# Attention loop reordered across TensorE, ScalarE and VectorE: output projection split into two accumulating halves, x2n transposes delayed one trip, exps regrouped

A Trainium2 kernel in raw Bass, reviewed for correctness before it was run.

## The reference

~~~python
import numpy as np
import jax
import jax.numpy as jnp
def _softmax(x, axis=-1):
    return jax.nn.softmax(x, axis=axis)
def _gelu(x):
    return jax.nn.gelu(x, approximate=True)
def _silu(x):
    return jax.nn.silu(x)
def _sigmoid(x):
    return jax.nn.sigmoid(x)
def _layernorm(x, axis=-1, eps=1e-05):
    m = jnp.mean(x, axis=axis, keepdims=True)
    v = jnp.var(x, axis=axis, keepdims=True)
    return (x - m) / jnp.sqrt(v + eps)
def _scatter_add(tgt, idx, src, axis=0):
    return tgt.at[idx].add(src)
def _segment_sum(src, seg, n):
    return jax.ops.segment_sum(src, seg, n)
kernel_name = 'mk_xattn_ffn_d1_seqx_r4_265f0b'
def setup_inputs(seed: int=0):
    np.random.seed(seed)
    _w = jnp.asarray
    def _rec_inputs():
        import jax
        import jax.numpy as jnp
        _rk = jax.random.key(seed)
        x = 7.22e-05 + 1 * jax.random.normal(jax.random.fold_in(_rk, 1), (8, 112, 512), jnp.float32)
        _lenS = 112 - jax.random.randint(jax.random.fold_in(_rk, 7), (8,), 0, max(1, 112 // 4) + 1, jnp.int32)
        _lenS2 = 375 - jax.random.randint(jax.random.fold_in(_rk, 8), (8,), 0, max(1, 375 // 4) + 1, jnp.int32)
        _ctx_512P = jax.random.normal(jax.random.fold_in(_rk, 11), (8, 16, 128), jnp.float32)
        _ctx_512c = jax.random.dirichlet(jax.random.fold_in(_rk, 511), 0.3 * jnp.ones((16,), jnp.float32), (8, 375))
        _ctx_512t = jnp.einsum('bsk,bkd->bsd', _ctx_512c, _ctx_512P)
        _ctx_512t = _ctx_512t * jax.lax.rsqrt(jnp.mean(jnp.square(_ctx_512t)) + 1e-12) * 0.953939
        ctx_512 = -0.000514642 + 1.00011 * (_ctx_512t + 0.3 * jax.random.normal(jax.random.fold_in(_rk, 611), (8, 375, 128), jnp.float32))
        return (x, ctx_512)
    x, ctx_512 = _rec_inputs()
    def _L0_xattn_setup():
        import jax, jax.numpy as jnp
        import numpy as np
        B, S, H, NH, L = (2, 512, 512, 16, 128)
        HD = H // NH
        key = jax.random.key(seed)
        k1, k2, k3, k4, k5 = jax.random.split(key, 5)
        scale = 0.02
        return {'q': jax.random.normal(k1, (B, S, H), dtype=jnp.float32), 'latent_kv': jax.random.normal(k2, (B, S, L), dtype=jnp.float32), 'Wq': jax.random.normal(k3, (H, H), dtype=jnp.float32) * scale, 'Wkv_expand': jax.random.normal(k4, (2 * H, L), dtype=jnp.float32) * scale, 'Wout': jax.random.normal(k5, (H, H), dtype=jnp.float32) * scale}
    _L0_xattn_all = _L0_xattn_setup()
    _L0_xattn_in = {k: v for k, v in _L0_xattn_all.items() if k in ('Wq', 'Wkv_expand', 'Wout')}
    del _L0_xattn_all
    def _L0_ffn_setup():
        import jax, jax.numpy as jnp
        import numpy as np
        TOP_K = 2
        key = jax.random.key(seed)
        ks = jax.random.split(key, 6)
        B, S, H, F, E = (1, 512, 512, 352, 8)
        Fs = 2 * F
        std = jnp.float32(0.02)
        return {'hidden_states': jax.random.normal(ks[0], (B, S, H), jnp.float32), 'gate_weight': jax.random.normal(ks[1], (E, H), jnp.float32) * std, 'gate_up_weights': jax.random.normal(ks[2], (E, 2 * F, H), jnp.float32) * std, 'down_weights': jax.random.normal(ks[3], (E, H, F), jnp.float32) * std, 'shared_gate_up': jax.random.normal(ks[4], (2 * Fs, H), jnp.float32) * std, 'shared_down': jax.random.normal(ks[5], (H, Fs), jnp.float32) * std}
    _L0_ffn_all = _L0_ffn_setup()
    _L0_ffn_in = {k: v for k, v in _L0_ffn_all.items() if k in ('gate_weight', 'gate_up_weights', 'down_weights', 'shared_gate_up', 'shared_down')}
    del _L0_ffn_all
    return {'x': x, 'ctx_512': ctx_512, 'L0_xattn_Wq': _L0_xattn_in['Wq'], 'L0_xattn_Wkv_expand': _L0_xattn_in['Wkv_expand'], 'L0_xattn_Wout': _L0_xattn_in['Wout'], 'L0_ffn_gate_weight': _L0_ffn_in['gate_weight'], 'L0_ffn_gate_up_weights': _L0_ffn_in['gate_up_weights'], 'L0_ffn_down_weights': _L0_ffn_in['down_weights'], 'L0_ffn_shared_gate_up': _L0_ffn_in['shared_gate_up'], 'L0_ffn_shared_down': _L0_ffn_in['shared_down']}
def reference(x, ctx_512, L0_xattn_Wq, L0_xattn_Wkv_expand, L0_xattn_Wout, L0_ffn_gate_weight, L0_ffn_gate_up_weights, L0_ffn_down_weights, L0_ffn_shared_gate_up, L0_ffn_shared_down):
    import jax
    import jax.numpy as jnp
    def _L0_xattn_ref(q, latent_kv, Wq, Wkv_expand, Wout):
        import jax, jax.numpy as jnp
        import numpy as np
        B, S, H, NH, L = (2, 512, 512, 16, 128)
        HD = H // NH
        b, sq, _ = q.shape
        sk = latent_kv.shape[1]
        qp = q @ Wq.T
        kv = latent_kv @ Wkv_expand.T
        k, v = jnp.split(kv, 2, axis=-1)
        qh = qp.reshape(b, sq, NH, HD).transpose(0, 2, 1, 3)
        kh = k.reshape(b, sk, NH, HD).transpose(0, 2, 1, 3)
        vh = v.reshape(b, sk, NH, HD).transpose(0, 2, 1, 3)
        inv_sqrt_d = 1.0 / jnp.sqrt(jnp.float32(HD))
        scores = jnp.einsum('bhqd,bhkd->bhqk', qh, kh) * inv_sqrt_d
        causal = jnp.tril(jnp.ones((sq, sk), dtype=bool))
        scores = jnp.where(causal, scores, jnp.finfo(scores.dtype).min)
        attn = jax.nn.softmax(scores, axis=-1)
        out = jnp.einsum('bhqk,bhkd->bhqd', attn, vh)
        out = out.transpose(0, 2, 1, 3).reshape(b, sq, H)
        return out @ Wout.T
    def _L0_ffn_ref(hidden_states, gate_weight, gate_up_weights, down_weights, shared_gate_up, shared_down):
        import jax, jax.numpy as jnp
        import numpy as np
        TOP_K = 2
        B, S, H = hidden_states.shape
        E, twoF, _ = gate_up_weights.shape
        F = twoF // 2
        T = B * S
        x = hidden_states.reshape(T, H)
        logits = x @ gate_weight.T
        scores = jax.nn.softmax(logits, axis=-1)
        topk_w, topk_idx = jax.lax.top_k(scores, TOP_K)
        combine = jnp.zeros((T, E), x.dtype).at[jnp.arange(T)[:, None], topk_idx].add(topk_w)
        gu = jnp.einsum('th,efh->tef', x, gate_up_weights)
        act = jax.nn.silu(gu[..., :F]) * gu[..., F:]
        y = jnp.einsum('tef,te,ehf->th', act, combine, down_weights)
        Fs = shared_gate_up.shape[0] // 2
        sgu = x @ shared_gate_up.T
        sact = jax.nn.silu(sgu[:, :Fs]) * sgu[:, Fs:]
        y = y + sact @ shared_down.T
        return y.reshape(B, S, H)
    x = x + _L0_xattn_ref(_layernorm(x, axis=-1), ctx_512, L0_xattn_Wq, L0_xattn_Wkv_expand, L0_xattn_Wout)
    x = x + _L0_ffn_ref(_layernorm(x, axis=-1), L0_ffn_gate_weight, L0_ffn_gate_up_weights, L0_ffn_down_weights, L0_ffn_shared_gate_up, L0_ffn_shared_down)
    return x
_drawn_inputs = setup_inputs
def setup_inputs(seed=0):
    import zlib
    import numpy as np
    out = dict(_drawn_inputs(seed))
    spreads = {}
    factors = {'L0_xattn_Wq': 8.0,
     'L0_ffn_gate_weight': 5.505,
     'L0_ffn_gate_up_weights': 4.622,
     'L0_ffn_down_weights': 4.645,
     'L0_ffn_shared_gate_up': 3.661,
     'L0_ffn_shared_down': 3.662}
    for name, (base, spread) in spreads.items():
        noise = np.random.default_rng([zlib.crc32(name.encode()), seed]).standard_normal(out[name].shape)
        drawn = base * np.exp(spread * noise) if base else spread * noise
        out[name] = jnp.asarray(drawn.astype(out[name].dtype))
    for name, factor in factors.items():
        out[name] = (out[name] * factor).astype(out[name].dtype)
    return out
~~~

## The kernel before

This version passed the check below.

~~~python
import numpy as np
import concourse.bass as bass
from concourse import mybir
from concourse.alu_op_type import AluOpType as ALU
ACT = mybir.ActivationFunctionType
F32 = mybir.dt.float32
U32 = mybir.dt.uint32
I32 = mybir.dt.int32
F32R = mybir.dt.float32r
AX = mybir.AxisListType
P = 128
LN_EPS = 1e-5
MASKED = -3.0e38
class SbufMap:
    def __init__(self, nc):
        self.nc = nc
        self.at = -(-nc.sbuf_base // 32) * 32
    def region(self, nbytes):
        start, self.at = self.at, self.at + -(-nbytes // 32) * 32
        assert self.at <= self.nc.sbuf_usable_end, self.at
        return start
    def tensor(self, name, shape, dtype=F32):
        return self.inside([self.region(4 * int(np.prod(shape[1:]))), None], name, shape, dtype)
    def inside(self, cursor, name, shape, dtype=F32):
        nbytes = -(-4 * int(np.prod(shape[1:])) // 32) * 32
        t = self.nc.alloc_sbuf_tensor_at(name, shape, dtype, offset=cursor[0])
        cursor[0] += nbytes
        assert cursor[1] is None or cursor[0] <= cursor[1], name
        return t
def build(nc, x, ctxT, wqT, wkvT, woT, gateT, guT, dnT, sguT, sdnT, out):
    NB, SQ, H = x.shape
    L = ctxT.shape[0]
    C = H // P
    HD = 32
    NH = H // HD
    R = P // HD
    E = guT.shape[0]
    F = dnT.shape[1]
    FS = sdnT.shape[0]
    T = NB * SQ
    TOPK = 2
    NT = (TOPK * T + E * (P - 1)) // P
    FK = [(k, min(P, F - k)) for k in range(0, F, P)]
    FSK = [(k, min(P, FS - k)) for k in range(0, FS, P)]
    NQ = 4
    TQ = T // NQ
    BQ = NB // NQ
    SCALE = float(np.float32(1.0) / np.sqrt(np.float32(HD)))
    assert L == P and NT == 21 and NB == 8 and R == 4 and TQ == BQ * SQ
    m = SbufMap(nc)
    GU, DN = C * 2 * F, len(FK) * H
    w_exp_at = m.region(4 * E * (GU + DN))
    w_gu = nc.alloc_sbuf_tensor_at("w_gu", [P, E * GU], F32, offset=w_exp_at)
    w_dn = nc.alloc_sbuf_tensor_at("w_dn", [P, E * DN], F32, offset=w_exp_at + 4 * E * GU)
    w_shared_at = m.region(4 * (C * 2 * FS + len(FSK) * H))
    shared = [w_shared_at, m.at]
    w_sgu = m.inside(shared, "w_sgu", [P, C, 2 * FS])
    att2 = list(shared)
    w_sdn = m.inside(shared, "w_sdn", [P, len(FSK), H])
    xres = m.tensor("xres", [SQ, NB, H])
    x2nT_at = m.region(4 * C * T)
    x2nT = nc.alloc_sbuf_tensor_at("x2nT", [P, C, T], F32, offset=x2nT_at)
    ident = m.tensor("ident", [P, P])
    w_gate = m.tensor("w_gate", [P, C, E])
    small = [m.at, nc.sbuf_usable_end]
    BLK = 4
    NBLK = NB // BLK
    W = BLK * SQ
    att = [w_exp_at, w_shared_at]
    def loaded_and_split(name, shape):
        at = att[0]
        raw = m.inside(att, name, shape)
        lo = nc.alloc_sbuf_tensor_at(name + "_lo", shape, F32R, offset=at)
        return raw, (m.inside(att, name + "_hi", shape, F32R), lo)
    w_q, w_q2 = loaded_and_split("w_q", [P, C, H])
    w_kv, w_kv2 = loaded_and_split("w_kv", [P, 2 * H])
    w_o, w_o2 = loaded_and_split("w_o", [P, C, H])
    ctx, ctx2 = loaded_and_split("ctx", [P, NB, SQ])
    mask = m.inside(att, "mask", [SQ, C, SQ])
    xn = [m.inside(att, f"xn{i}", [SQ, H]) for i in range(2)]
    xnT = (m.inside(att, "xnT_hi", [P, C, W], F32R), m.inside(att, "xnT_lo", [P, C, W], F32R))
    qT = [m.inside(att, f"qT{i}", [P, C, W]) for i in range(NBLK)]
    kT = [m.inside(att, f"kT{i}", [P, C, W]) for i in range(NBLK)]
    v_sb = m.inside(att, "v_sb", [SQ, H])
    score = [m.inside(att2, f"score{r}", [SQ, C, SQ]) for r in range(R)]
    prob = [m.inside(att, f"prob{r}", [SQ, C, SQ]) for r in range(R)]
    probT = [m.inside(att, f"probT{r}", [SQ, C, SQ]) for r in range(R)]
    oT = (m.inside(att2, "oT_hi", [P, C, SQ], F32R), m.inside(att2, "oT_lo", [P, C, SQ], F32R))
    keep = [att[0], w_shared_at]
    keep_from = keep[0]
    x2n = m.inside(keep, "x2n", [SQ, H])
    x2n_all = m.inside(keep, "x2n_all", [SQ, NB, H])
    loop = [x2nT_at, x2nT_at + 4 * C * T]
    xsT = m.inside(loop, "xsT", [P, C, P])
    silu_e = m.inside(loop, "silu_e", [P, F])
    act_e = m.inside(loop, "act_e", [P, F])
    actT_e = m.inside(loop, "actT_e", [P, len(FK), P])
    y_sb = m.inside(loop, "y_sb", [P, H])
    gath = [w_shared_at, m.at]
    y_tok = m.inside(gath, "y_tok", [SQ, NB, TOPK, H])
    sb = lambda name, shape, dtype=F32: m.inside(small, name, shape, dtype)
    silu_s = [sb(f"silu_s{i}", [P, TQ]) for i in range(2)]
    actT_s = sb("actT_s", [P, len(FSK), TQ])
    xs_in = sb("xs_in", [P, H])
    zeros = xs_in
    negmax = sb("negmax", [SQ, R, C])
    rowsum = sb("rowsum", [SQ, R, C])
    rrow = sb("rrow", [SQ, R, C])
    bn1, mv1, var1, rstd1 = (sb(n, [SQ, NB, k]) for n, k in (("bn1", 6), ("mv1", 2), ("var1", 1), ("rstd1", 1)))
    bn2, mv2, var2, rstd2 = (sb(n, [SQ, NB, k]) for n, k in (("bn2", 6), ("mv2", 2), ("var2", 1), ("rstd2", 1)))
    minus_half = sb("minus_half", [SQ, 1])
    sb = lambda name, shape, dtype=F32: m.inside(keep, name, shape, dtype)
    tri = sb("tri", [SQ, SQ])
    ones = sb("ones", [SQ, P])
    down8 = sb("down8", [SQ, NB, E])
    below = sb("below", [P, E, E])
    thresh = sb("thresh", [P, E, T // P])
    tile_no = sb("tile_no", [1, NT, E])
    rt = lambda name: sb(name, [SQ, NB, E])
    logit, pexp, prb, eq, cand, oh1, oh2, prb2 = (rt(n) for n in "logit pexp prb eq cand oh1 oh2 prb2".split())
    rv = lambda name: sb(name, [SQ, NB])
    lmax, lsum, lrec, first1, first2 = (rv(n) for n in "lmax lsum lrec first1 first2".split())
    topw = m.inside(small, "topw", [SQ, TOPK, NB])
    picked = sb("picked", [SQ, NB + 1, E])
    before = sb("before", [SQ, NB + 1, E])
    count = sb("count", [P, E])
    overs = sb("over", [P, E, T // P])
    tiles = sb("tiles", [P, E])
    tilesb = sb("tilesb", [P, E, E])
    base = sb("base", [P, E])
    slot = rt("slot")
    slot1 = rt("slot1")
    slot2 = rt("slot2")
    slot_i = m.inside(small, "slot_i", [SQ, TOPK, NB], U32)
    started = sb("started", [1, NT, E])
    eid_f = sb("eid_f", [1, NT])
    eid = m.inside(small, "eid", [1, NT], I32)
    bank = [nc.alloc_psum_tensor(f"bank{i}", [P, 512], F32) for i in range(8)]
    S = bank[0:4]
    A, B, CC, D = bank[4:8]
    xs_dram = nc.dram_tensor("xs_dram", [NT * P, H], F32, kind="Internal")
    ys_dram = nc.dram_tensor("ys_dram", [NT * P, H], F32, kind="Internal")
    names = (
        "x0 xrest wq wkv wo wgate ctx sgu sdnw we "
        "const zt sel zero "
        "ctx_hi ctx_lo wkv_hi wkv_lo wq_hi wq_lo wo_hi wo_lo "
        "bs1 st1 rs1a rs1b xn T1 xnT_hi xnT_lo Q QT K KT V Vs "
        "S ms mask exp rr prob PT probT O oT_hi oT_lo "
        "op x1 bs2 st2 rs2a rs2b x2n cp T2 x2T "
        "lg rt rtc lexp trip rank pos scat "
        "sg ssil sact sdn sres "
        "xin Tx xsT eg esil eact Ta aT edn ey yst fin out").split()
    s = {n: nc.alloc_semaphore(f"s_{n}") for n in names}
    s_gat = [nc.alloc_semaphore(f"s_gat{b}") for b in range(NB)]
    def chunked(b, n=H):
        return b[0:SQ, 0:n]
    def wait_alone(eng, sem, value):
        eng.wait_ge(sem, value)
        eng.nop(nofuse=True)
    with nc.Block() as block:
        @block.sync
        def _(sp):
            sp.dma_start(ctx[:, :, :], ctxT[:, :, 0:SQ]).then_inc(s["ctx"], 16)
            sp.dma_start(xres[:, 0, :], x[0]).then_inc(s["x0"], 16)
            sp.dma_start(w_kv[:, :], wkvT).then_inc(s["wkv"], 16)
            sp.dma_start(xres[:, 1:NB, :], x[1:NB].rearrange("b q d -> q b d")).then_inc(s["xrest"], 16)
            sp.dma_start(w_q[:, :, :], wqT.rearrange("(c p) d -> p c d", p=P)).then_inc(s["wq"], 16)
            sp.dma_start(w_o[:, :, :], woT.rearrange("(c p) d -> p c d", p=P)).then_inc(s["wo"], 16)
            sp.dma_start(w_gate[:, :, :], gateT).then_inc(s["wgate"], 16)
            sp.wait_ge(s["zt"], 1)
            sp.dma_start(xs_dram[:, :].rearrange("(n p) d -> p n d", p=P),
                         zeros[:, :].unsqueeze(1).to_broadcast([P, NT, H])).then_inc(s["zero"], 16)
            sp.dma_start(w_sgu[:, :, :], sguT).then_inc(s["sgu"], 16)
            def load_gu(e, sem):
                sp.dma_start(w_gu[:, e * GU:(e + 1) * GU], guT[e].rearrange("p c f -> p (c f)")).then_inc(sem, 16)
            def load_dn(e, sem):
                k2 = F // P * P
                at = w_dn[:, e * DN:(e + 1) * DN].rearrange("p (k d) -> p k d", d=H)
                sp.dma_start(at[:, 0:k2 // P, :],
                             dnT[e, 0:k2, :].rearrange("(k p) d -> p k d", p=P)).then_inc(sem, 16)
                sp.dma_start(at[0:F - k2, k2 // P, :], dnT[e, k2:F, :]).then_inc(sem, 16)
            n_early = sum(w_exp_at + 4 * (E * GU + (e + 1) * DN) <= keep_from for e in range(E))
            sp.wait_ge(s["op"], NB)
            whole = FS // P * P
            sp.dma_start(w_sdn[:, 0:whole // P, :],
                         sdnT[0:whole, :].rearrange("(k p) d -> p k d", p=P)).then_inc(s["sdnw"], 16)
            sp.dma_start(w_sdn[0:FS - whole, whole // P, :], sdnT[whole:FS, :]).then_inc(s["sdnw"], 16)
            for e in range(E):
                load_gu(e, s["we"])
            for e in range(n_early):
                load_dn(e, s["we"])
            sp.wait_ge(s["pos"], 3)
            sp.wait_ge(s["scat"], 16 * TOPK * NB)
            for e in range(n_early, E):
                load_dn(e, s["we"])
            def load_x(i):
                sp.dma_start(xs_in[:, :], xs_dram[bass.ds(i * P, P), :]).then_inc(s["xin"], 16)
            def store_y(i):
                sp.dma_start(ys_dram[bass.ds(i * P, P), :], y_sb[:, :]).then_inc(s["yst"], 16)
            load_x(0)
            sp.wait_ge(s["Tx"], 1)
            load_x(1)
            with sp.Fori(1, NT - 1) as i:
                sp.wait_ge(s["Tx"], i + 1)
                load_x(i + 1)
                sp.wait_ge(s["ey"], i)
                store_y(i - 1)
            for i in (NT - 2, NT - 1):
                sp.wait_ge(s["ey"], i + 1)
                store_y(i)
            for b in range(NB):
                sp.wait_ge(s["fin"], b + 1)
                sp.dma_start(out[b], xres[:, b, :]).then_inc(s["out"], 16)
            sp.wait_ge(s["out"], 16 * NB)
        @block.gpsimd
        def _(pool):
            cnt = [0]
            def own(ins):
                cnt[0] += 1
                ins.then_inc(s["sel"], 1)
                pool.wait_ge(s["sel"], cnt[0])
            own(pool.memset(ident[:, :], 0.0))
            pool.affine_select(out=ident[:, :], in_=ident[:, :], compare_op=ALU.not_equal, fill=1.0, base=0,
                               pattern=[[-1, P]], channel_multiplier=1).then_inc(s["const"], 1)
            pool.memset(minus_half[:, :], -0.5).then_inc(s["const"], 1)
            pool.memset(zeros[:, :], 0.0).then_inc(s["zt"], 1)
            own(pool.memset(mask[:, :, :], 0.0))
            pool.affine_select(out=mask[:, :, :], in_=mask[:, :, :], compare_op=ALU.is_ge, fill=MASKED, base=0,
                               pattern=[[0, C], [-1, SQ]], channel_multiplier=1).then_inc(s["const"], 1)
            pool.wait_ge(s["const"], 3)
            def rstd(n, stats, var, rs, mv, own_sem, done):
                pool.wait_ge(s[stats], n + 1)
                pool.tensor_scalar(var[:, n, :], mv[:, n, 1:2], LN_EPS, 1.0, ALU.add, ALU.mult).then_inc(s[own_sem], 1)
                pool.wait_ge(s[own_sem], n + 1)
                pool.tensor_tensor(rs[:, n, :], var[:, n, :], minus_half[:, :], ALU.pow).then_inc(s[done], 1)
            for n in range(NB):
                rstd(n, "st1", var1, rstd1, mv1, "rs1a", "rs1b")
            pool.wait_ge(s["wo"], 16)
            pool.tensor_copy(w_o2[0][:, :, :], w_o[:, :, :]).then_inc(s["wo_hi"], 1)
            pool.wait_ge(s["wo_hi"], 1)
            pool.tensor_tensor(w_o2[1][:, :, :], w_o[:, :, :], w_o2[0][:, :, :].bitcast(F32), ALU.subtract)\
                .then_inc(s["wo_lo"], 1)
            own(pool.memset(tri[:, :], 1.0))
            own(pool.affine_select(out=tri[:, :], in_=tri[:, :], compare_op=ALU.is_gt, fill=0.0, base=0,
                                   pattern=[[1, SQ]], channel_multiplier=-1))
            own(pool.memset(ones[:, :], 1.0))
            own(pool.iota(down8[:, :, :], [[0, NB], [-1, E]], base=E, channel_multiplier=0,
                          allow_small_or_imprecise_dtypes=True))
            own(pool.memset(below[:, :, :], 1.0))
            own(pool.affine_select(out=below[:, :, :], in_=below[:, :, :], compare_op=ALU.is_gt, fill=0.0, base=0,
                                   pattern=[[1, E], [-1, E]], channel_multiplier=0))
            own(pool.iota(thresh[:, :, :], [[0, E], [P, T // P]], base=0, channel_multiplier=0,
                          allow_small_or_imprecise_dtypes=True))
            own(pool.iota(tile_no[:, :, :], [[1, NT], [0, E]], base=0, channel_multiplier=0,
                          allow_small_or_imprecise_dtypes=True))
            pool.memset(before[:, 0:1, :], 0.0).then_inc(s["const"], 1)
            for n in range(NB):
                rstd(n, "st2", var2, rstd2, mv2, "rs2a", "rs2b")
                pool.wait_ge(s["x2n"], n + 1)
                pool.tensor_copy(x2n_all[:, n, :], x2n[:, :]).then_inc(s["cp"], 1)
            pool.wait_ge(s["zero"], 16)
            pool.wait_ge(s["cp"], NB)
            pool.wait_ge(s["pos"], 2)
            for b in range(NB):
                for k in range(TOPK):
                    pool.indirect_dma_start(
                        out=xs_dram[:, :], out_offset=bass.IndirectOffsetOnAxis(ap=slot_i[:, k, b:b + 1], axis=0),
                        in_=x2n_all[:, b, :], in_offset=None).then_inc(s["scat"], 16)
            pool.wait_ge(s["yst"], 16 * NT)
            for b in range(NB):
                for k in range(TOPK):
                    pool.indirect_dma_start(
                        out=y_tok[:, b, k, :], out_offset=None, in_=ys_dram[:, :],
                        in_offset=bass.IndirectOffsetOnAxis(ap=slot_i[:, k, b:b + 1], axis=0)).then_inc(s_gat[b], 16)
        @block.tensor
        def _(pe):
            def transposes(dst, src):
                for c in range(C):
                    ins = pe.transpose(dst[:, c * SQ:(c + 1) * SQ], src[:, c * P:(c + 1) * P], ident[0:SQ, 0:SQ])
                return ins
            def product(dst, terms):
                passes = [(a[i], b[j]) for a, b in terms for i, j in ((1, 0), (0, 1), (0, 0))]
                for n, (a, b) in enumerate(passes):
                    ins = pe.matmul(dst, a, b, start=n == 0, stop=n == len(passes) - 1)
                return ins
            def both(pair, *at):
                return tuple(t[at] for t in pair)
            every = slice(None)
            def t1(n, bank_):
                pe.wait_ge(s["xn"], n + 1)
                transposes(bank_, xn[n % 2]).then_inc(s["T1"], 1)
            def q_proj(k, j, bank_):
                product(bank_[:, 0:W], [(both(w_q2, every, c, slice(j * P, (j + 1) * P)), both(xnT, every, c, every))
                                        for c in range(C)]).then_inc(s["Q"], 1)
            def k_proj(k, j, bank_):
                product(bank_[:, 0:W], [(both(w_kv2, every, slice(j * P, (j + 1) * P)),
                                         both(ctx2, every, slice(k * BLK, (k + 1) * BLK), every))]).then_inc(s["K"], 1)
            def v_proj(n):
                product(A[0:SQ, :], [(both(ctx2, every, n, every), both(w_kv2, every, slice(H, 2 * H)))])\
                    .then_inc(s["V"], 1)
            def out_proj(n):
                pe.wait_ge(s["oT_hi"], n + 1)
                pe.wait_ge(s["oT_lo"], n + 1)
                product(D[0:SQ, :], [(both(oT, every, c, every), both(w_o2, every, c, every)) for c in range(C)])\
                    .then_inc(s["op"], 1)
            def t2(n):
                pe.wait_ge(s["x2n"], n + 1)
                transposes(B, x2n).then_inc(s["T2"], 1)
            def scores(b):
                k, cols = b // BLK, slice(b % BLK * SQ, (b % BLK + 1) * SQ)
                pe.wait_ge(s["QT"], C * (k + 1))
                pe.wait_ge(s["KT"], C * (k + 1))
                for c in range(C):
                    for r in range(R):
                        rows = slice(HD * r, HD * (r + 1))
                        ins = pe.matmul(S[r][0:SQ, c * SQ:(c + 1) * SQ], qT[k][rows, c, cols], kT[k][rows, c, cols],
                                        start=True, stop=True)
                        if c == C - 1:
                            ins.then_inc(s["S"], 1)
            pe.wait_ge(s["const"], 3)
            for what in ("ctx_hi", "ctx_lo", "wkv_hi", "wkv_lo"):
                pe.wait_ge(s[what], 1)
            for j in range(C):
                k_proj(0, j, bank[4 + j])
            for n in range(BLK):
                t1(n, S[n])
            for what, value in (("wq_hi", 1), ("wq_lo", 1), ("xnT_hi", BLK), ("xnT_lo", BLK)):
                pe.wait_ge(s[what], value)
            for j in range(C):
                pe.wait_ge(s["KT"], j + 1)
                q_proj(0, j, bank[4 + j])
            scores(0)
            for n in range(BLK, NB):
                pe.wait_ge(s["QT"], n - BLK + 1)
                t1(n, bank[n])
            pe.wait_ge(s["xnT_hi"], BLK + 1)
            pe.wait_ge(s["xnT_lo"], BLK + 1)
            v_proj(0)
            pe.wait_ge(s["xnT_hi"], NB)
            pe.wait_ge(s["xnT_lo"], NB)
            def fill(j):
                q_proj(1, j, D)
                k_proj(1, j, CC)
            fill(0)
            for b in range(NB):
                if b + 1 < NB:
                    pe.wait_ge(s["mask"], R * (b + 1))
                    scores(b + 1)
                if 1 <= b + 1 < C:
                    pe.wait_ge(s["QT"], C + b + 1)
                    if b >= 2:
                        pe.wait_ge(s["x1"], b - 1)
                    pe.wait_ge(s["KT"], C + b + 1)
                    if b >= 1:
                        pe.wait_ge(s["oT_hi"], b)
                        pe.wait_ge(s["oT_lo"], b)
                    fill(b + 1)
                for r in range(R):
                    pe.wait_ge(s["prob"], R * b + r + 1)
                    if r == 0:
                        pe.wait_ge(s["Vs"], b + 1)
                    if r == 1 and b >= 2:
                        pe.wait_ge(s["x2T"], b - 1)
                    if r >= 2:
                        pe.wait_ge(s["probT"], R * b + r - 1)
                    for c in range(C):
                        ins = pe.transpose((A, B)[r % 2][0:SQ, c * SQ:(c + 1) * SQ], prob[r][:, c, :],
                                           ident[0:SQ, 0:SQ])
                    ins.then_inc(s["PT"], 1)
                if b >= 1:
                    pe.wait_ge(s["QT"], C * NBLK if b >= C - 1 else C + b + 1)
                    if b >= 2:
                        pe.wait_ge(s["x1"], b - 1)
                    if b == 1:
                        pe.wait_ge(s["wo_hi"], 1)
                        pe.wait_ge(s["wo_lo"], 1)
                    out_proj(b - 1)
                pe.wait_ge(s["KT"], C * NBLK if b >= C - 1 else C + b + 2)
                for h in range(NH):
                    r, c = h % R, h // R
                    if c == 0:
                        pe.wait_ge(s["probT"], R * b + r + 1)
                    ins = pe.matmul(CC[HD * r:HD * (r + 1), c * SQ:(c + 1) * SQ], v_sb[:, h * HD:(h + 1) * HD],
                                    probT[r][:, c, :], start=True, stop=True)
                ins.then_inc(s["O"], 1)
                if b + 1 < NB:
                    v_proj(b + 1)
                if b >= 1:
                    t2(b - 1)
            pe.wait_ge(s["x1"], NB - 1)
            out_proj(NB - 1)
            def shared_block(q):
                for j, (k, w) in enumerate(FSK):
                    n = len(FSK) * q + j
                    G, U = S[j % 2], S[2 + j % 2]
                    if j >= 2:
                        wait_alone(pe, s["sact"], n - 1)
                    for dst, f0 in ((G, k), (U, FS + k)):
                        for c in range(C):
                            ins = pe.matmul(dst[0:w, 0:TQ], w_sgu[:, c, f0:f0 + w], x2nT[:, c, bass.ds(q * TQ, TQ)],
                                            start=c == 0, stop=c == C - 1)
                    ins.then_inc(s["sg"], 1)
                pe.wait_ge(s["sdnw"], 32)
                for t in range(BQ):
                    dst = (A, D)[t]
                    for j, (k, w) in enumerate(FSK):
                        if t == 0:
                            pe.wait_ge(s["sact"], len(FSK) * q + j + 1)
                        ins = pe.matmul(dst[0:SQ, :], actT_s[0:w, j, t * SQ:(t + 1) * SQ], w_sdn[0:w, j, :],
                                        start=j == 0, stop=j == len(FSK) - 1)
                    ins.then_inc(s["sdn"], 1)
            pe.wait_ge(s["sgu"], 16)
            pe.wait_ge(s["mask"], R * NB)
            pe.wait_ge(s["x2T"], NB - 1)
            pe.wait_ge(s["x1"], NB)
            t2(NB - 1)
            shared_block(0)
            pe.wait_ge(s["x2T"], NB)
            pe.wait_ge(s["wgate"], 16)
            for b in range(NB):
                for c in range(C):
                    ins = pe.matmul(B[0:SQ, b * E:(b + 1) * E], x2nT[:, c, b * SQ:(b + 1) * SQ], w_gate[:, c, :],
                                    start=c == 0, stop=c == C - 1)
            ins.then_inc(s["lg"], 1)
            pe.wait_ge(s["sres"], BQ)
            shared_block(1)
            pe.wait_ge(s["trip"], 1)
            pe.matmul(B[0:SQ, 0:NB * E], tri[:, :], picked[:, 0:NB, :], start=True, stop=False)
            pe.matmul(B[0:SQ, 0:NB * E], ones[:, 0:SQ], before[:, 0:NB, :], start=False, stop=True).then_inc(s["rank"], 1)
            pe.matmul(CC[:, 0:E], ones[:, :], before[:, NB, :], start=True, stop=True).then_inc(s["rank"], 1)
            with pe.Fori(2, NQ) as q:
                pe.wait_ge(s["sres"], BQ * q)
                shared_block(q)
            def gate_up(i):
                pe.wait_ge(s["xsT"], i + 1)
                e = pe.value_load(eid[0:1, bass.ds(i, 1)], min_val=0, max_val=E - 1)
                for dst, f0 in ((S[0], 0), (S[1], F)):
                    for c in range(C):
                        ins = pe.matmul(dst[:, 0:F], xsT[:, c, :], w_gu[:, bass.ds(e * GU + (c * 2 * F + f0), F)],
                                        start=c == 0, stop=c == C - 1)
                    ins.then_inc(s["eg"], 1)
            def t_x(i):
                pe.wait_ge(s["xin"], 16 * i + 16)
                for c in range(C):
                    ins = pe.transpose(S[2][:, c * P:(c + 1) * P], xs_in[:, c * P:(c + 1) * P], ident[:, :])
                ins.then_inc(s["Tx"], 1)
            def down(i):
                pe.wait_ge(s["aT"], i + 1)
                e = pe.value_load(eid[0:1, bass.ds(i, 1)], min_val=0, max_val=E - 1)
                for j, (k, w) in enumerate(FK):
                    ins = pe.matmul(A[:, :], actT_e[0:w, j, :], w_dn[0:w, bass.ds(e * DN + j * H, H)],
                                    start=j == 0, stop=j == len(FK) - 1)
                ins.then_inc(s["edn"], 1)
            def t_act(i):
                pe.wait_ge(s["eact"], i + 1)
                for j, (k, w) in enumerate(FK):
                    ins = pe.transpose(S[3][0:w, j * P:(j + 1) * P], act_e[:, k:k + w], ident[:, :])
                ins.then_inc(s["Ta"], 1)
            pe.wait_ge(s["sres"], NB)
            t_x(0)
            pe.wait_ge(s["pos"], 3)
            pe.wait_ge(s["we"], 16 * 3 * E)
            gate_up(0)
            t_x(1)
            t_act(0)
            gate_up(1)
            t_x(2)
            down(0)
            t_act(1)
            with pe.Fori(2, NT - 1) as i:
                gate_up(i)
                t_x(i + 1)
                pe.wait_ge(s["ey"], i - 1)
                down(i - 1)
                t_act(i)
            gate_up(NT - 1)
            pe.wait_ge(s["ey"], NT - 2)
            down(NT - 2)
            t_act(NT - 1)
            pe.wait_ge(s["ey"], NT - 1)
            down(NT - 1)
        @block.scalar
        def _(act):
            def copy_out(dst, src, sem):
                act.activation(dst, src, ACT.Copy).then_inc(s[sem], 1)
            def as_chunks(b, w=SQ, p=P):
                return b[0:p, 0:C * w].rearrange("p (c q) -> p c q", c=C)
            def hi(dst, src, sem):
                copy_out(dst, src, sem)
            def put_xnT(n, bank_):
                act.wait_ge(s["T1"], n + 1)
                at = n % BLK * SQ
                hi(xnT[0][:, :, at:at + SQ], as_chunks(bank_), "xnT_hi")
            def put_qT(k, j, bank_):
                act.wait_ge(s["Q"], C * k + j + 1)
                copy_out(qT[k][:, j, :], bank_[:, 0:W], "QT")
            def put_kT(k, j, bank_):
                act.wait_ge(s["K"], C * k + j + 1)
                copy_out(kT[k][:, j, :], bank_[:, 0:W], "KT")
            def put_v(n):
                act.wait_ge(s["V"], n + 1)
                copy_out(v_sb[:, :], A[0:SQ, :], "Vs")
            def put_x2T(n):
                act.wait_ge(s["T2"], n + 1)
                copy_out(x2nT[:, :, n * SQ:(n + 1) * SQ], as_chunks(B), "x2T")
            def exps(b, r):
                act.wait_ge(s["mask"], R * b + r + 1)
                if b >= 1:
                    act.wait_ge(s["PT"], R * (b - 1) + r + 1)
                for c in range(C):
                    ins = act.activation(prob[r][:, c, :], score[r][:, c, :], ACT.Exp, bias=negmax[:, r, c:c + 1],
                                         accum_out=rowsum[:, r, c:c + 1])
                ins.then_inc(s["exp"], 1)
            def put_pT(b, r):
                act.wait_ge(s["PT"], R * b + r + 1)
                copy_out(probT[r][:, :, :], as_chunks((A, B)[r % 2], p=SQ), "probT")
            act.wait_ge(s["ctx"], 16)
            hi(ctx2[0][:, :, :], ctx[:, :, :], "ctx_hi")
            act.wait_ge(s["wkv"], 16)
            hi(w_kv2[0][:, :], w_kv[:, :], "wkv_hi")
            for j in range(C):
                put_kT(0, j, bank[4 + j])
            act.wait_ge(s["wq"], 16)
            hi(w_q2[0][:, :, :], w_q[:, :, :], "wq_hi")
            for n in range(BLK):
                put_xnT(n, S[n])
            for j in range(C):
                put_qT(0, j, bank[4 + j])
            for n in range(BLK, NB):
                put_xnT(n, bank[n])
                exps(0, n - BLK)
            put_v(0)
            put_qT(1, 0, D)
            put_kT(1, 0, CC)
            for b in range(NB):
                if 1 <= b + 1 < C:
                    put_qT(1, b + 1, D)
                    put_kT(1, b + 1, CC)
                for r in range(R):
                    put_pT(b, r)
                    if b + 1 < NB:
                        exps(b + 1, r)
                act.wait_ge(s["O"], b + 1)
                hi(oT[0][:, :, :], as_chunks(CC), "oT_hi")
                if b + 1 < NB:
                    put_v(b + 1)
                if b >= 1:
                    put_x2T(b - 1)
            def shared_silu(q):
                for j, (k, w) in enumerate(FSK):
                    act.wait_ge(s["sg"], len(FSK) * q + j + 1)
                    act.activation(silu_s[j % 2][0:w, :], S[j % 2][0:w, 0:TQ], ACT.Silu).then_inc(s["ssil"], 1)
            put_x2T(NB - 1)
            shared_silu(0)
            act.wait_ge(s["rt"], 1)
            act.activation(pexp[:, :, :], logit[:, :, :], ACT.Exp).then_inc(s["lexp"], 1)
            shared_silu(1)
            with act.Fori(2, NQ) as q:
                shared_silu(q)
            def put_xsT(i):
                act.wait_ge(s["Tx"], i + 1)
                copy_out(xsT[:, :, :], as_chunks(S[2], w=P), "xsT")
            def silu(i):
                act.wait_ge(s["eg"], 2 * i + 1)
                act.activation(silu_e[:, :], S[0][:, 0:F], ACT.Silu).then_inc(s["esil"], 1)
            def put_y(i, wait=True):
                act.wait_ge(s["edn"], i + 1)
                if wait:
                    act.wait_ge(s["yst"], 16 * i)
                copy_out(y_sb[:, :], A[:, :], "ey")
            act.wait_ge(s["sdn"], NB)
            put_xsT(0)
            silu(0)
            put_xsT(1)
            silu(1)
            put_xsT(2)
            put_y(0, wait=False)
            with act.Fori(2, NT - 1) as i:
                silu(i)
                put_xsT(i + 1)
                put_y(i - 1)
            silu(NT - 1)
            put_y(NT - 2)
            put_y(NT - 1)
        @block.vector
        def _(dve):
            def stats(n, bn, mv, own_sem, done):
                dve.bn_stats(bn[:, n, :], xres[:, n, :]).then_inc(s[own_sem], 1)
                dve.wait_ge(s[own_sem], n + 1)
                dve.bn_aggr(mv[:, n, :], bn[:, n, :]).then_inc(s[done], 1)
            def apply(n, dst, mv, rs, ready, done):
                dve.wait_ge(s[ready], n + 1)
                dve.tensor_scalar(dst[:, :], xres[:, n, :], mv[:, n, 0:1], rs[:, n, :],
                                  ALU.subtract, ALU.mult).then_inc(s[done], 1)
            def lo(parts, src, hi_sem, value, sem, at):
                dve.wait_ge(s[hi_sem], value)
                hi_, lo_ = (t[at] for t in parts)
                dve.tensor_tensor(lo_, src, hi_.bitcast(F32), ALU.subtract).then_inc(s[sem], 1)
            def as_chunks(b):
                return b[:, 0:C * SQ].rearrange("p (c q) -> p c q", c=C)
            def stats1(n):
                stats(n, bn1, mv1, "bs1", "st1")
            def apply1(n):
                if n >= 2:
                    dve.wait_ge(s["T1"], n - 1)
                apply(n, xn[n % 2], mv1, rstd1, "rs1b", "xn")
            def xnT_lo(n, bank_):
                at = n % BLK * SQ
                lo(xnT, as_chunks(bank_), "xnT_hi", n + 1, "xnT_lo", (slice(None), slice(None), slice(at, at + SQ)))
            def add_attention(n):
                dve.wait_ge(s["op"], n + 1)
                dve.tensor_tensor(xres[:, n, :], xres[:, n, :], D[0:SQ, :], ALU.add).then_inc(s["x1"], 1)
                dve.wait_ge(s["x1"], n + 1)
                stats(n, bn2, mv2, "bs2", "st2")
            def apply2(n):
                if n >= 1:
                    dve.wait_ge(s["cp"], n)
                    dve.wait_ge(s["T2"], n)
                apply(n, x2n, mv2, rstd2, "rs2b", "x2n")
            def masked(b, r):
                dve.wait_ge(s["S"], R * b + r + 1)
                dve.scalar_tensor_tensor(out=score[r][:, :, :].rearrange("p c k -> p (c k)"),
                                         in0=S[r][0:SQ, 0:C * SQ], scalar=SCALE,
                                         in1=mask[:, :, :].rearrange("p c k -> p (c k)"),
                                         op0=ALU.mult, op1=ALU.add).then_inc(s["ms"], 1)
                dve.wait_ge(s["ms"], R * b + r + 1)
                dve.tensor_reduce(negmax[:, r, :], score[r][:, :, :], AX.X, ALU.max, negate=True)\
                   .then_inc(s["mask"], 1)
            def normalised(b, r):
                dve.wait_ge(s["exp"], R * b + r + 1)
                dve.reciprocal(rrow[:, r, :], rowsum[:, r, :]).then_inc(s["rr"], 1)
                dve.wait_ge(s["rr"], R * b + r + 1)
                dve.tensor_tensor(prob[r][:, :, :], prob[r][:, :, :],
                                  rrow[:, r, :].unsqueeze(2).to_broadcast([SQ, C, SQ]), ALU.mult)\
                   .then_inc(s["prob"], 1)
            whole = slice(None)
            dve.wait_ge(s["x0"], 16)
            stats1(0)
            dve.wait_ge(s["ctx"], 16)
            lo(ctx2, ctx[:, :, :], "ctx_hi", 1, "ctx_lo", (whole, whole, whole))
            apply1(0)
            dve.wait_ge(s["wkv"], 16)
            lo(w_kv2, w_kv[:, :], "wkv_hi", 1, "wkv_lo", (whole, whole))
            dve.wait_ge(s["xrest"], 16)
            stats1(1)
            stats1(2)
            apply1(1)
            stats1(3)
            apply1(2)
            xnT_lo(0, S[0])
            apply1(3)
            xnT_lo(1, S[1])
            dve.wait_ge(s["wq"], 16)
            lo(w_q2, w_q[:, :, :], "wq_hi", 1, "wq_lo", (whole, whole, whole))
            xnT_lo(2, S[2])
            xnT_lo(3, S[3])
            for n in range(BLK, NB):
                stats1(n)
            apply1(BLK)
            apply1(BLK + 1)
            dve.wait_ge(s["const"], 3)
            masked(0, 0)
            masked(0, 1)
            xnT_lo(BLK, bank[BLK])
            apply1(BLK + 2)
            masked(0, 2)
            xnT_lo(BLK + 1, bank[BLK + 1])
            apply1(BLK + 3)
            masked(0, 3)
            for n in range(BLK + 2, NB):
                xnT_lo(n, bank[n])
            for r in range(R):
                normalised(0, r)
            for b in range(NB):
                if b + 1 < NB:
                    for r in range(R):
                        masked(b + 1, r)
                if b >= 1:
                    add_attention(b - 1)
                if b + 1 < NB:
                    normalised(b + 1, 0)
                    normalised(b + 1, 1)
                if b >= 1:
                    apply2(b - 1)
                if b + 1 < NB:
                    normalised(b + 1, 2)
                lo(oT, as_chunks(CC), "oT_hi", b + 1, "oT_lo", (whole, whole, whole))
                if b + 1 < NB:
                    normalised(b + 1, 3)
            add_attention(NB - 1)
            apply2(NB - 1)
            def shared_act(q):
                for j, (k, w) in enumerate(FSK):
                    dve.wait_ge(s["ssil"], len(FSK) * q + j + 1)
                    dve.tensor_tensor(actT_s[0:w, j, :], S[2 + j % 2][0:w, 0:TQ], silu_s[j % 2][0:w, :], ALU.mult)\
                       .then_inc(s["sact"], 1)
                for t in range(BQ):
                    dve.wait_ge(s["sdn"], BQ * q + t + 1)
                    at = xres[:, bass.ds(q * BQ + t, 1), :].rearrange("q b d -> q (b d)")
                    dve.tensor_tensor(at, at, (A, D)[t][0:SQ, :], ALU.add).then_inc(s["sres"], 1)
            cnt = [0]
            def link(ins):
                cnt[0] += 1
                ins.then_inc(s["rtc"], 1)
                dve.wait_ge(s["rtc"], cnt[0])
            def over_e(v):
                return v.unsqueeze(2).to_broadcast([SQ, NB, E])
            def pick(p, top, first, oh):
                link(dve.tensor_reduce(top, p[:, :, :], AX.X, ALU.max))
                link(dve.tensor_tensor(eq[:, :, :], p[:, :, :], over_e(top), ALU.is_equal))
                link(dve.tensor_tensor(cand[:, :, :], eq[:, :, :], down8[:, :, :], ALU.mult))
                link(dve.tensor_reduce(first[:, :], cand[:, :, :], AX.X, ALU.max))
                link(dve.tensor_tensor(oh[:, :, :], down8[:, :, :], over_e(first[:, :]), ALU.is_equal))
            shared_act(0)
            dve.wait_ge(s["lg"], 1)
            dve.wait_ge(s["const"], 4)
            lg = B[0:SQ, 0:NB * E].rearrange("p (b e) -> p b e", e=E)
            link(dve.tensor_reduce(lmax[:, :], lg, AX.X, ALU.max))
            dve.tensor_tensor(logit[:, :, :], lg, over_e(lmax[:, :]), ALU.subtract).then_inc(s["rt"], 1)
            dve.wait_ge(s["lexp"], 1)
            link(dve.tensor_reduce(lsum[:, :], pexp[:, :, :], AX.X, ALU.add))
            link(dve.reciprocal(lrec[:, :], lsum[:, :]))
            link(dve.tensor_tensor(prb[:, :, :], pexp[:, :, :], over_e(lrec[:, :]), ALU.mult))
            pick(prb, topw[:, 0, :], first1, oh1)
            link(dve.scalar_tensor_tensor(out=prb2[:, :, :], in0=oh1[:, :, :], scalar=-2.0, in1=prb[:, :, :],
                                          op0=ALU.mult, op1=ALU.add))
            pick(prb2, topw[:, 1, :], first2, oh2)
            link(dve.tensor_tensor(picked[:, 0:NB, :], oh1[:, :, :], oh2[:, :, :], ALU.add))
            for b in range(NB):
                last = dve.tensor_tensor(before[:, b + 1, :], before[:, b, :], picked[:, b, :], ALU.add)
                if b < NB - 1:
                    link(last)
            last.then_inc(s["trip"], 1)
            shared_act(1)
            dve.wait_ge(s["rank"], 2)
            link(dve.tensor_copy(count[:, :], CC[:, 0:E]))
            link(dve.tensor_tensor(overs[:, :, :], count[:, :].unsqueeze(2).to_broadcast([P, E, T // P]),
                                   thresh[:, :, :], ALU.is_gt))
            link(dve.tensor_reduce(tiles[:, :], overs[:, :, :], AX.X, ALU.add))
            link(dve.tensor_tensor(tilesb[:, :, :], tiles[:, :].unsqueeze(1).to_broadcast([P, E, E]),
                                   below[:, :, :], ALU.mult))
            link(dve.tensor_reduce(base[:, :], tilesb[:, :, :], AX.X, ALU.add))
            link(dve.scalar_tensor_tensor(out=slot[:, :, :], in0=base[0:SQ, :].unsqueeze(1).to_broadcast([SQ, NB, E]),
                                          scalar=float(P), in1=B[0:SQ, 0:NB * E].rearrange("p (b e) -> p b e", e=E),
                                          op0=ALU.mult, op1=ALU.add))
            link(dve.tensor_tensor(slot1[:, :, :], slot[:, :, :], oh1[:, :, :], ALU.mult))
            link(dve.tensor_tensor(slot2[:, :, :], slot[:, :, :], oh2[:, :, :], ALU.mult))
            with nc.allow_low_precision(reason="slots are whole numbers under 2^24, exact in both types"):
                dve.tensor_reduce(slot_i[:, 0, :], slot1[:, :, :], AX.X, ALU.add).then_inc(s["pos"], 1)
                dve.tensor_reduce(slot_i[:, 1, :], slot2[:, :, :], AX.X, ALU.add).then_inc(s["pos"], 1)
            link(dve.tensor_tensor(started[:, :, :], tile_no[:, :, :], base[0:1, :].unsqueeze(1).to_broadcast([1, NT, E]),
                                   ALU.is_ge))
            link(dve.tensor_reduce(eid_f[:, :], started[:, :, :], AX.X, ALU.add))
            dve.tensor_scalar(eid[:, :], eid_f[:, :], -1.0, None, ALU.add).then_inc(s["pos"], 1)
            with dve.Fori(2, NQ) as q:
                shared_act(q)
            def expert_act(i):
                dve.wait_ge(s["esil"], i + 1)
                dve.wait_ge(s["eg"], 2 * i + 2)
                dve.tensor_tensor(act_e[:, :], S[1][:, 0:F], silu_e[:, :], ALU.mult).then_inc(s["eact"], 1)
                dve.wait_ge(s["Ta"], i + 1)
                whole, rest = F // P, F % P
                dve.tensor_copy(actT_e[:, 0:whole, :], S[3][:, 0:whole * P].rearrange("p (k t) -> p k t", k=whole))
                dve.tensor_copy(actT_e[0:rest, whole, :], S[3][0:rest, whole * P:(whole + 1) * P]).then_inc(s["aT"], 1)
            expert_act(0)
            with dve.Fori(1, NT) as i:
                expert_act(i)
            for b in range(NB):
                dve.wait_ge(s_gat[b], 16 * TOPK)
                link(dve.scalar_tensor_tensor(out=xres[:, b, :], in0=y_tok[:, b, 0, :], scalar=topw[:, 0, b:b + 1],
                                              in1=xres[:, b, :], op0=ALU.mult, op1=ALU.add))
                dve.scalar_tensor_tensor(out=xres[:, b, :], in0=y_tok[:, b, 1, :], scalar=topw[:, 1, b:b + 1],
                                         in1=xres[:, b, :], op0=ALU.mult, op1=ALU.add).then_inc(s["fin"], 1)
def kernel(x, ctx_512, L0_xattn_Wq, L0_xattn_Wkv_expand, L0_xattn_Wout, L0_ffn_gate_weight,
           L0_ffn_gate_up_weights, L0_ffn_down_weights, L0_ffn_shared_gate_up, L0_ffn_shared_down):
    import concourse.bacc as bacc
    from concourse.bass_utils import run_bass_kernel_spmd
    def by_rows(w):
        t = np.swapaxes(np.asarray(w), -1, -2)
        t = t.reshape(*t.shape[:-2], t.shape[-2] // P, P, t.shape[-1])
        return np.swapaxes(t, -3, -2)
    arrays = {
        "x": x,
        "ctxT": np.asarray(ctx_512).transpose(2, 0, 1),
        "wqT": np.asarray(L0_xattn_Wq).T,
        "wkvT": np.asarray(L0_xattn_Wkv_expand).T,
        "woT": np.asarray(L0_xattn_Wout).T,
        "gateT": by_rows(L0_ffn_gate_weight),
        "guT": by_rows(L0_ffn_gate_up_weights),
        "dnT": np.swapaxes(np.asarray(L0_ffn_down_weights), 1, 2),
        "sguT": by_rows(L0_ffn_shared_gate_up),
        "sdnT": np.asarray(L0_ffn_shared_down).T,
    }
    arrays = {n: np.ascontiguousarray(a) for n, a in arrays.items()}
    nc = bacc.Bacc("TRN2", target_bir_lowering=False, num_devices=1, dynamic_dma_scratch_size=8192)
    args = [nc.dram_tensor(n, a.shape, F32, kind="ExternalInput").ap() for n, a in arrays.items()]
    out = nc.dram_tensor("out", x.shape, F32, kind="ExternalOutput").ap()
    build(nc, *args, out)
    result = run_bass_kernel_spmd(nc, [arrays], core_ids=[0])
    return result.results[0]["out"]
~~~

## The change

The change fills TensorE's waiting time in the per-batch attention loop. The output projection of the previous batch is issued as two halves of one accumulation group, the first placed between the probability transposes and the second right after the last of them, so matmuls run while ScalarE copies `probT` out. The transpose of `x2n` moves to the start of a later trip, ScalarE copies two `probT` tiles before each exp group and leaves the last two exps until after `put_v`, and VectorE forms `oT_lo` before `apply2`.

~~~diff
--- before.py
+++ after.py
@@ -277,12 +277,12 @@
             def transposes(dst, src):
                 for c in range(C):
                     ins = pe.transpose(dst[:, c * SQ:(c + 1) * SQ], src[:, c * P:(c + 1) * P], ident[0:SQ, 0:SQ])
                 return ins
-            def product(dst, terms):
+            def product(dst, terms, start=True, stop=True):
                 passes = [(a[i], b[j]) for a, b in terms for i, j in ((1, 0), (0, 1), (0, 0))]
                 for n, (a, b) in enumerate(passes):
-                    ins = pe.matmul(dst, a, b, start=n == 0, stop=n == len(passes) - 1)
+                    ins = pe.matmul(dst, a, b, start=start and n == 0, stop=stop and n == len(passes) - 1)
                 return ins
             def both(pair, *at):
                 return tuple(t[at] for t in pair)
             every = slice(None)
@@ -297,13 +297,15 @@
                                          both(ctx2, every, slice(k * BLK, (k + 1) * BLK), every))]).then_inc(s["K"], 1)
             def v_proj(n):
                 product(A[0:SQ, :], [(both(ctx2, every, n, every), both(w_kv2, every, slice(H, 2 * H)))])\
                     .then_inc(s["V"], 1)
-            def out_proj(n):
+            def out_proj(n, first, last):
                 pe.wait_ge(s["oT_hi"], n + 1)
                 pe.wait_ge(s["oT_lo"], n + 1)
-                product(D[0:SQ, :], [(both(oT, every, c, every), both(w_o2, every, c, every)) for c in range(C)])\
-                    .then_inc(s["op"], 1)
+                ins = product(D[0:SQ, :], [(both(oT, every, c, every), both(w_o2, every, c, every))
+                                           for c in range(first, last)], first == 0, last == C)
+                if last == C:
+                    ins.then_inc(s["op"], 1)
             def t2(n):
                 pe.wait_ge(s["x2n"], n + 1)
                 transposes(B, x2n).then_inc(s["T2"], 1)
             def scores(b):
@@ -342,8 +344,10 @@
                 q_proj(1, j, D)
                 k_proj(1, j, CC)
             fill(0)
             for b in range(NB):
+                if b >= 2:
+                    t2(b - 2)
                 if b + 1 < NB:
                     pe.wait_ge(s["mask"], R * (b + 1))
                     scores(b + 1)
                 if 1 <= b + 1 < C:
@@ -366,16 +370,18 @@
                     for c in range(C):
                         ins = pe.transpose((A, B)[r % 2][0:SQ, c * SQ:(c + 1) * SQ], prob[r][:, c, :],
                                            ident[0:SQ, 0:SQ])
                     ins.then_inc(s["PT"], 1)
-                if b >= 1:
-                    pe.wait_ge(s["QT"], C * NBLK if b >= C - 1 else C + b + 1)
-                    if b >= 2:
-                        pe.wait_ge(s["x1"], b - 1)
-                    if b == 1:
-                        pe.wait_ge(s["wo_hi"], 1)
-                        pe.wait_ge(s["wo_lo"], 1)
-                    out_proj(b - 1)
+                    if b >= 1 and r == 1:
+                        pe.wait_ge(s["QT"], C * NBLK if b >= C - 1 else C + b + 1)
+                        if b >= 2:
+                            pe.wait_ge(s["x1"], b - 1)
+                        if b == 1:
+                            pe.wait_ge(s["wo_hi"], 1)
+                            pe.wait_ge(s["wo_lo"], 1)
+                        out_proj(b - 1, 0, C // 2)
+                    if b >= 1 and r == 3:
+                        out_proj(b - 1, C // 2, C)
                 pe.wait_ge(s["KT"], C * NBLK if b >= C - 1 else C + b + 2)
                 for h in range(NH):
                     r, c = h % R, h // R
                     if c == 0:
@@ -384,12 +390,11 @@
                                     probT[r][:, c, :], start=True, stop=True)
                 ins.then_inc(s["O"], 1)
                 if b + 1 < NB:
                     v_proj(b + 1)
-                if b >= 1:
-                    t2(b - 1)
+            t2(NB - 2)
             pe.wait_ge(s["x1"], NB - 1)
-            out_proj(NB - 1)
+            out_proj(NB - 1, 0, C)
             def shared_block(q):
                 for j, (k, w) in enumerate(FSK):
                     n = len(FSK) * q + j
                     G, U = S[j % 2], S[2 + j % 2]
@@ -535,22 +540,26 @@
             for b in range(NB):
                 if 1 <= b + 1 < C:
                     put_qT(1, b + 1, D)
                     put_kT(1, b + 1, CC)
-                for r in range(R):
+                if b >= 2:
+                    put_x2T(b - 2)
+                for r in range(0, R, 2):
                     put_pT(b, r)
+                    put_pT(b, r + 1)
                     if b + 1 < NB:
-                        exps(b + 1, r)
+                        exps(b + 1, r // 2)
                 act.wait_ge(s["O"], b + 1)
                 hi(oT[0][:, :, :], as_chunks(CC), "oT_hi")
                 if b + 1 < NB:
                     put_v(b + 1)
-                if b >= 1:
-                    put_x2T(b - 1)
+                    exps(b + 1, 2)
+                    exps(b + 1, 3)
             def shared_silu(q):
                 for j, (k, w) in enumerate(FSK):
                     act.wait_ge(s["sg"], len(FSK) * q + j + 1)
                     act.activation(silu_s[j % 2][0:w, :], S[j % 2][0:w, 0:TQ], ACT.Silu).then_inc(s["ssil"], 1)
+            put_x2T(NB - 2)
             put_x2T(NB - 1)
             shared_silu(0)
             act.wait_ge(s["rt"], 1)
             act.activation(pexp[:, :, :], logit[:, :, :], ACT.Exp).then_inc(s["lexp"], 1)
@@ -679,14 +688,13 @@
                     add_attention(b - 1)
                 if b + 1 < NB:
                     normalised(b + 1, 0)
                     normalised(b + 1, 1)
+                lo(oT, as_chunks(CC), "oT_hi", b + 1, "oT_lo", (whole, whole, whole))
                 if b >= 1:
                     apply2(b - 1)
                 if b + 1 < NB:
                     normalised(b + 1, 2)
-                lo(oT, as_chunks(CC), "oT_hi", b + 1, "oT_lo", (whole, whole, whole))
-                if b + 1 < NB:
                     normalised(b + 1, 3)
             add_attention(NB - 1)
             apply2(NB - 1)
             def shared_act(q):
~~~

## The check

The check is the build for the chip, then a run in the instruction-level simulator with its race detector on. The run must end, and the outputs must be finite and agree with the reference within bounds. The ways it can end:

A. it passes
B. a data race: two accesses to the same memory (SBUF, PSUM or DRAM) that nothing orders, a PSUM bank conflict among them
C. a semaphore race: a wait that different increments can meet, or an increment or clear that is not ordered with a wait and can change what the wait sees
D. deadlock or hang: instructions wait on each other for ever, whether the build finds the cycle, the simulator stops, or the run times out
E. NaN or inf turns up in an output or on the way
F. wrong values: finite, but they differ from the reference by more than the check allows
G. a read of memory that was never written or still holds another tile's data, or an access out of bounds
H. the build refuses the kernel: no space, an operand or instruction that the hardware rules do not allow, or a check of the builder such as low-precision accumulation
I. the chip stops the program with an error

## The review, before the run

**Split accumulation in D.** `product(..., first == 0, last == C)` starts the group in the first half and stops it in the second. Between the halves PE only transposes into A and B. These are other banks, so D's written-bits survive, and `op` is raised once per batch. Safe.

**oT.** ScalarE rewrites it after `act.wait_ge(s["O"], b + 1)`. PE raises `O` after both halves of `out_proj(b - 1)`. `oT_lo` follows `oT_hi`. Safe.

**CC.** Both halves wait for `oT_hi` and `oT_lo` of batch b-1 before the PV matmuls overwrite CC. The `KT` wait of `C + b + 2` covers the k projection issued in the same trip. Safe.

**B.** `t2(b - 2)` follows the previous trip's PV, which waited for every `probT`. The r == 1 transposes wait for `x2T` at b-1, which `put_x2T(b - 2)` supplies. The tail counts come to 7 and 8. Safe.

**prob, score, rowsum.** `exps(b + 1, r)` still waits for `PT`, and `masked` follows `normalised` of the previous batch. The new index `r // 2` gives 0 and 1, then 2 and 3 follow. Each is done once and in order. Safe.

**Deadlock.** `t2(b - 2)` waits for `apply2(b - 2)`, which belongs to VectorE's trip b-1. That trip needs PE's trip b-1, ScalarE's exps and `oT_hi` copy of that trip, and GpSimd's `rs2b` and `cp`. `normalised(b + 1, 2)` needs exps after `put_v(b + 1)`, whose `V` comes before PE's next trip. No cycle found.

**D between the second-block Q projections and the output projection.** This place deserves the least trust. `fill(b + 1)` writes D through `q_proj(1, b + 1, D)`, and ScalarE reads it in `put_qT(1, b + 1, D)`. The output projection then overwrites D behind `pe.wait_ge(s["QT"], C * NBLK if b >= C - 1 else C + b + 1)`.

Count for b = 1, with C = 4:
- Block 0 gives QT = 4, `put_qT(1, 0)` gives 5, and `put_qT(1, 1)` in ScalarE's trip 0 gives 6.
- PE's trip 1 waits for QT >= 6, then issues `fill(2)`, which writes D again. The copy of that result raises QT to 7.
- The wait before `out_proj(0, 0, 2)` is for QT >= 6, which is already met. It does not cover the copy of chunk 2.

The old placement hid this. `out_proj` followed the r = 2 and r = 3 transposes, which wait for `probT` of this trip. ScalarE raises that after `put_qT(1, 2, D)` in its program order. The new placement is right after r == 1, before any `probT` wait of the trip.

The remaining waits of trip 1 do not help:
- `prob` >= 6 comes from exps that ScalarE issued in trip 0.
- `Vs` >= 2 is `put_v(1)` in trip 0.
- `oT_hi` and `oT_lo` >= 1 belong to batch 0.
- `wo_hi` and `wo_lo` come from GpSimd's preparation.
- The `x2T` wait and the `x1` wait apply only from b = 2.

So PE's starting matmul into `D[0:SQ, :]` and ScalarE's read of `D[:, 0:W]` are unordered. They share the bank on all four quadrants. The Trainium skill's PSUM page makes such a pairing a collision whichever columns are touched. If PE wins, `qT[1][:, 2, :]` takes projection data.

At b = 2 the wait is 7 where 8 is needed, but `x2T` >= 1 comes from `put_x2T(0)`, which ScalarE now runs after `put_qT(1, 3, D)`. From b = 3 the wait is 8. Only trip 1 is open.

In time, ScalarE may well finish first, since `k_proj` and eight transposes lie between. A detector that goes by ordering still reports the pair. Wrong values would need an actual overlap.

Chances: A 9%, B 84%, C 1%, D 2%, E 0.5%, F 2%, G 0.5%, H 0.5%, I 0.5%.

Forecast: B

## The result

The version failed with a data race.

~~~text
PsumBankConflict: PSUM bank conflict (core 0): Activation READ(bank7) and the earlier PE WRITE(bank7) both use PSUM bank 7, partitions 0-31, and nothing orders them: the earlier instruction is PE instruction #237 and engine Activation is only synchronized with PE instructions through #220. Two engines may not access one 2048-byte PSUM bank within the same 32-partition quadrant at the same time, reads included and whether or not their bytes overlap (here partitions 0-111 on PE and 0-127 on Activation): the bank is one single-ported RAM per partition and the hardware does not arbitrate. On trn2 the NEFF runs to completion and NRT reports TRAINIUM_NC_ERROR_TYPE_PSUM_COLLISION (NRT_EXEC_COMPLETED_WITH_ERR, code 1004), a colliding read can return corrupted data and a colliding Activation or DVE write is mostly dropped; measured for every pairing of a PE write, an Activation read or write and a DVE read or write in one block, clean across quadrants and across banks. Order the two with a semaphore wait, or put them on different banks. (neuron-cc's scheduler fences such pairs, in a pass concourse does not run; Tile serializes the accesses to each PSUM bank.)
Prior Instruction I-761 :  PE Matmult out=[dt.float32@bank7_set:[[512, 112], [1, 512]]] in=[dt.float32r@w_o_hi_65_set+512:[[2048, 128], [1, 512]], dt.float32r@oT_hi_91_set+112:[[448, 128], [1, 112]]] start_tensor_calc=False stop_tensor_calc=False tile_size=(128, 128) tile_position=(0, 0) 
Current Instruction I-2245 : ACT Activation wait:S[s_Q]>=7 out=[dt.float32@qT1_75_set+896:[[1792, 128], [1, 448]]] in=[dt.float32@bank7_set:[[512, 128], [1, 448]], 0, 1, 0] func=ActivationFunctionType.Copy  update:S[s_QT]++1
~~~

## The repair

A later version passed the same check. Against the failing version:

~~~diff
--- before.py
+++ after.py
@@ -372,7 +372,7 @@
                                            ident[0:SQ, 0:SQ])
                     ins.then_inc(s["PT"], 1)
                     if b >= 1 and r == 1:
-                        pe.wait_ge(s["QT"], C * NBLK if b >= C - 1 else C + b + 1)
+                        pe.wait_ge(s["QT"], C * NBLK if b >= C - 1 else C + b + 2)
                         if b >= 2:
                             pe.wait_ge(s["x1"], b - 1)
                         if b == 1:
~~~

## Why

The fault is the early place of the first projection half. The new line `out_proj(b - 1, 0, C // 2)` sits under `if b >= 1 and r == 1:`, behind the old wait `pe.wait_ge(s["QT"], C * NBLK if b >= C - 1 else C + b + 1)`. That count is one short for the new position.

D is `bank[7]`, since `A, B, CC, D = bank[4:8]`. In the attention loop it holds two things in turn: the second-block Q projections from `fill`, and the attention output projection.

`QT` counts ScalarE's copies of the Q projections:
- The four `put_qT(0, j)` bring it to 4.
- `put_qT(1, 0, D)` brings it to 5.
- `put_qT(1, 1, D)`, in ScalarE's trip b = 0, brings it to 6.
- `put_qT(1, 2, D)`, in trip b = 1, brings it to 7.

In trip b = 1 PE issues `fill(2)`, which writes chunk 2 into D. It then transposes r = 0 and r = 1 and waits for `QT` >= 1 + C + b = 6. That value was met before `fill(2)` wrote anything. PE may therefore start the projection of batch 0 in D while ScalarE still owes the copy of chunk 2.

The tool message fits this pair:
- The copy waits for `S[s_Q]>=7`, which is `C * k + j + 1` for k = 1, j = 2.
- It writes `qT1` at 896 = 2 × 448, which is chunk 2.
- The matmul reads `w_o_hi` at 512 and `oT_hi` at 112, both c = 1, with start and stop false. That is the sixth and last pass of the first half.

Counting only matmuls and transposes from 1, the twelve passes of `q_proj(1, 2, D)` end at 220. Three passes of `k_proj` reach 223, eight transposes reach 231, and six projection passes reach 237. Those are the message's two numbers. ScalarE knows PE through the end of `q_proj`, and nothing holds PE back until the copy is done.

Before the change the same short count was harmless. `out_proj` then followed the r = 2 and r = 3 transposes. In trip 1, r = 2 waits for `probT` >= 5, and `put_pT(1, 0)` raises that after `put_qT(1, 2, D)` in ScalarE's order. The wait that really protected D was the one on `probT`, and the move took the projection out from behind it.

The diff also moves ScalarE work closer to the copy. `exps(b + 1, 2)` and `exps(b + 1, 3)` now follow `put_v(b + 1)`, so in trip 0 eight activations run just before `put_qT(1, 2, D)`. This can make ScalarE later, but it is not what leaves the pair unordered.

The repair is one line: `C + b + 2` in place of `C + b + 1`. At b = 1 PE now waits for `QT` >= 7, the copy of chunk 2. At b = 2 it waits for 8, where D was already ordered by the `x2T` wait, because `put_x2T(0)` follows `put_qT(1, 3, D)`. From b = 3 the value is 8 as before. The wait orders the write after the read, so it cures the fault and does not merely quiet the checker. It adds no cycle: `put_qT(1, 2, D)` needs `Q` from `fill(2)`, which PE has already issued, and the ScalarE work in front of it waits on nothing that PE issues later. The later version kept the split accumulation, the moved `t2` and the regrouped exps, and it passed, so those lines needed no repair.

The evidence does not settle how many values would have been wrong, or why the sixth pass is named and not the first.

## On a chip

Yes, it could do harm when the two overlap: the Trainium skill's PSUM page says a PE write and a ScalarE read on one bank and quadrant raise `PSUM_COLLISION` (status 1004) and that colliding reads mostly return wrong data. If PE finishes first without overlap, the code shows `qT[1][:, 2, :]` taking first-half projection sums in place of Q on partitions 0-111. No chip run is shown, so how the timing falls there is open.

## The review in hindsight

The review was right in letter and in place. The step that decided it was to count `QT` trip by trip ("is for QT >= 6, which is already met") and then to ask what had covered the gap before. It found the `probT` waits of r = 2 and r = 3 and saw that the new position comes ahead of them. It also closed the other waits between `fill(2)` and the projection one by one. It limited the fault to trip 1 by way of `x2T`, which agrees with the instruction count.

One remark on timing was weak: "In time, ScalarE may well finish first, since `k_proj` and eight transposes lie between." It weighed only PE's side. The same diff puts `exps(b + 1, 2)` and `exps(b + 1, 3)` directly in front of `put_qT(1, 2, D)` on ScalarE, and the message names the PE matmul as the earlier of the two. The forecast did not rest on that remark. The line "Wrong values would need an actual overlap." was too narrow: a projection write that lands before the copy gives wrong values without one.

## What to carry to other kernels

When a block moves earlier in an engine's program, list every wait it used to stand behind, including waits written for other buffers. One of them may have been its only protection. Then recompute each semaphore count at the new position, and check that the waits there cover every reader of what the bank holds at that point, those issued in the same trip included. A wait already satisfied before that bank's latest write does not cover the readers of that write.
